# A change to a kernel

A Trainium2 kernel in raw Bass. Each change is traced through the code before it is run; then its result is given, and at the end why.

## The inputs

From the reference program:

~~~python
kernel_name = 'mk_gnn_ffn_d1_gnn_r8_8d9202'
~~~

The reference program's inputs, by name, type and shape:

~~~text
x: float32 [6250, 256]
src: int32 [206250]
dst: int32 [206250]
L0_gnn_W: float32 [256, 256]
L0_gnn_b: float32 [256]
L0_gnn_prelu_a: float32 [256]
L0_ffn_Wr: float32 [256, 8]
L0_ffn_br: float32 [8]
L0_ffn_W1: float32 [8, 256, 512]
L0_ffn_b1: float32 [8, 512]
L0_ffn_W2: float32 [8, 512, 256]
L0_ffn_b2: float32 [8, 256]
L0_ffn_gamma: float32 [256]
L0_ffn_beta: float32 [256]
~~~

## The kernel

This version passes the check below. Parts that the changes do not touch are left out, as marked.

~~~python
from contextlib import ExitStack
import concourse.bass as bass
from concourse import mybir
ALU = mybir.AluOpType
ACT = mybir.ActivationFunctionType
AXX = mybir.AxisListType.X
F32 = mybir.dt.float32
F32R = mybir.dt.float32r
BF16 = mybir.dt.bfloat16
I32 = mybir.dt.int32
U32 = mybir.dt.uint32
ds = bass.ds
P = 128
LN_EPS = 1e-5
CAPACITY_FACTOR = 1.25
TOP_K = 2
GN = 4
GROUPS = P // GN
CPG = 2
CHUNKS = GROUPS * CPG
SC = 16
STEPS = CHUNKS // SC
BPS = SC // CPG // 2
U = 9
PARTS = ((0, 3), (3, 6), (6, 9))
RANGE = 48
def edge_columns(E):
    unit = 2 * RANGE
    return -(-(-(-E // P)) // unit) * unit
def padded_edges(E):
    return P * edge_columns(E) + max(P * U, edge_columns(E))
def gnn_ffn_kernel(nc, a, out, E):
    x, src, dst, pairs = a["x"], a["src"], a["dst"], a["pairs"]
    N, D = out.shape
    NX, _, F = a["W1"].shape
    T = -(-N // P)
    REST = N - (T - 1) * P
    KD, KF = D // P, F // P
    COLS = edge_columns(E)
    EDGES = P * COLS
    KEYS = GN * T
    HSTEPS = COLS // SC
    H_MAIN = 4 * (T // 2)
    H_FIRST = HSTEPS - H_MAIN
    NRANGE = COLS // RANGE
    BATCH = P * U
    MAXB = -(-EDGES // BATCH) + 1
    BIG = float(EDGES)
    CAP = float(-(-N * CAPACITY_FACTOR // NX))
    GT = 3
    NG = (T - 1) // GT
    CF = TOP_K * KF
    assert T % 2 == 1 and T == NG * GT + 1 and NG % 2 == 0
    assert H_FIRST > 0 and H_FIRST % 2 == 0 and STEPS % 2 == 0 and CPG == 2 and 2 * KEYS <= 512 and KEYS <= 256
    x1_dram = nc.dram_tensor("x1_dram", (T * P, D), F32, kind="Internal").ap()
    starts_dram = nc.dram_tensor("starts_dram", (T, GROUPS), I32, kind="Internal").ap()
    h_table = nc.dram_tensor("h_table", (T * P, 2 * D), F32, kind="Internal").ap()
    with ExitStack() as ctx:
        def sb(name, shape, dt=F32):
            return ctx.enter_context(nc.sbuf_tensor(name, shape, dt))
        def sem(name):
            return ctx.enter_context(nc.semaphore(name))
# ... lines 63 to 76 left out
        W = sb("W", [P, KD, D])
        Wr = sb("Wr", [P, KD, NX])
        br = sb("br", [1, NX])
        below = sb("below", [P, GROUPS + 1])
        before = sb("before", [T, T])
        block_key = sb("block_key", [P, T])
        group_key = sb("group_key", [P, GROUPS, CPG])
        unsorted = sb("unsorted", [P, 1])
        deg_sb = sb("deg_sb", [P, T])
        cum = sb("cum", [T, GROUPS + 1])
        total = sb("total", [T, GROUPS + 1])
        width = sb("width", [T, GROUPS])
        crowded = sb("crowded", [T, 1])
        starts = sb("starts", [T, GROUPS + 1], I32)
        flag = sb("flag", [1, 1], I32)
        starts_row = sb("starts_row", [1, T * GROUPS], I32)
        hot_src = sb("hot_src", [P, 2, P, SC], BF16)
        hot_key = sb("hot_key", [P, 2, KEYS, SC], BF16)
        raw = sb("raw", [P, 2, CHUNKS, 2], I32)
        blk_i = sb("blk_i", [P, CHUNKS], I32)
        wide = sb("wide", [P, CHUNKS])
        place = sb("place", [P, 2, CHUNKS], BF16)
        key = sb("key", [P, 2, CHUNKS], BF16)
        mv = sb("mv", [P, T, 2])
        mvb = sb("mvb", [P, 2])
        mean = sb("mean", [P, T])
        sd = sb("sd", [P, T])
        rstd = sb("rstd", [P, T])
        shift = sb("shift", [P, T])
        stats = sb("stats", [P, T, 6])
        xin = sb("xin", [P, 2, D])
        x1 = sb("x1", [P, 2, D])
        zst = sb("zst", [P, 2, D])
        low = sb("low", [P, D])
        agg = sb("agg", [P, D])
        neg = sb("neg", [P, D])
        route = sb("route", [1, 12, NX])
        route_ix = sb("route_ix", [1, 8], U32)
        zmean = sb("zmean", [P, KD])
        wts = sb("wts", [P, TOP_K])
        b1e = sb("b1e", [P, TOP_K, KF])
        WORD = 4
        TAB_AT = nc.sbuf_usable_end - (T * 2 * D + 2 * P * T) * WORD
        TAB_AT -= TAB_AT % 64
        ADJ_AT = TAB_AT + T * 2 * D * WORD
        REGION_END = ADJ_AT + 2 * P * T * WORD
        print("ROOM", TAB_AT - nc.sbuf_base)
        assert nc.sbuf_base <= TAB_AT, (nc.sbuf_base, TAB_AT)
        def tenants(at, end=REGION_END):
            place_at = [at]
            def take(name, shape, dt=F32):
                size = 2 if dt == BF16 else WORD
                for n in shape[1:]:
                    size *= n
                t = nc.alloc_sbuf_tensor_at(name, shape, dt, offset=place_at[0])
                place_at[0] += -(-size // 64) * 64
                assert place_at[0] <= end
                return t
            return take
        tab = tenants(TAB_AT)("tab", [P, T, 2 * D], F32R)
        room = tenants(ADJ_AT)
        adj = [room(f"adj{k}", [P, P * T], F32R) for k in range(2)]
        room = tenants(TAB_AT, ADJ_AT)
        xs = room("xs", [P, T, D])
        xn = room("xn", [P, 2, D])
        xnT = room("xnT", [P, 2, D])
        dst_all = room("dst_all", [P, COLS + 1], I32)
        low_i = room("low_i", [P, COLS], I32)
        high_i = room("high_i", [P, COLS], I32)
        low7 = room("low7", [P, COLS], BF16)
        high = room("high", [P, COLS], BF16)
        falls = room("falls", [P, COLS])
        hs = tenants(ADJ_AT)("hs", [P, T, D])
        room = tenants(ADJ_AT)
        rows = room("rows", [P, U, 2 * D])
        onehot = room("onehot", [P, U, P])
        dst_gen = room("dst_gen", [P, COLS], I32)
        hit = room("hit", [P, T, NRANGE])
        cand = room("cand", [P, T, NRANGE])
        gmin, gmax, gpos = (room(n, [P, NRANGE]) for n in ("gmin", "gmax", "gpos"))
        lim = room("lim", [P, 2, T])
        span = room("span", [T, 4])
        batch_starts = room("batch_starts", [T, MAXB])
        over = room("over", [T, MAXB])
        block_node = room("block_node", [P, T])
        table = room("table", [1, 3, T], I32)
        src_ix = [room(f"src_ix{h}", [P, hi - lo], I32) for h, (lo, hi) in enumerate(PARTS)]
        dst_ix = room("dst_ix", [P, U], I32)
        dst_loc = room("dst_loc", [P, U])
        room = tenants(TAB_AT)
        W1e = room("W1e", [P, TOP_K, KD, F])
        W2e = room("W2e", [P, TOP_K, KF, D])
        W1h, W1l = (room(n, [P, TOP_K, KD, F], F32R) for n in ("W1h", "W1l"))
        W2h, W2l = (room(n, [P, TOP_K, KF, D], F32R) for n in ("W2h", "W2l"))
        zTh, zTl = (room(n, [P, 2, KD, GT * P], F32R) for n in ("zTh", "zTl"))
        gh, gl = (room(n, [P, 2, CF, GT * P], F32R) for n in ("gh", "gl"))
        gf = room("gf", [P, 2, GT * P])
        x1f, zf, zb, x1b = (room(n, [P, 2, GT, D]) for n in ("x1f", "zf", "zb", "x1b"))
        pre = room("pre", [P, GT, D])
        res = room("res", [P, 2, D])
        b2e = room("b2e", [P, TOP_K, D])
        b2w = room("b2w", [P, D])
        stf = room("stf", [P, GT, 6])
        mvf = room("mvf", [P, GT, 2])
        vare = room("vare", [P, T])
        rstdf = room("rstdf", [P, T])
        banks = [ctx.enter_context(nc.psum_tensor(f"bank{i}", [P, 512], F32)) for i in range(8)]
        h_ps, turn_ps, deg = banks[0:2], banks[2:4], banks[4]
        cum_ps, off_ps, flag_ps = banks[5], banks[6], banks[7]
        adj_ps, acc, zsum, rt_ps = banks[0:BPS], banks[4:6], banks[6], banks[7]
        lim_ps = banks[0:2]
        table_ps = [banks[2][0:1, 128 * k:128 * k + T] for k in range(3)]
        zt_ps, h1_ps, y_ps = banks[0:2], banks[2:6], banks[6:8]
        held = sem("held")
        consts = sem("consts")
        x_parts = [(0, 12), (12, 24), (24, 36), (36, T)]
        x_in = [sem(f"x_in{i}") for i in range(len(x_parts))]
        edges_in = sem("edges_in")
        weights_in = sem("weights_in")
        dve_pro = sem("dve_pro")
        sd_made = sem("sd_made")
        xn_ready = sem("xn_ready")
        xn_turned = sem("xn_turned")
        xnT_ready = sem("xnT_ready")
        h_made = sem("h_made")
        h_kept = sem("h_kept")
        ones_ready = sem("ones_ready")
        counted = sem("counted")
        deg_ready = sem("deg_ready")
        cum_made = sem("cum_made")
        off_made = sem("off_made")
        flag_ready = sem("flag_ready")
        starts_out = sem("starts_out")
        starts_in = sem("starts_in")
        hi_made = sem("hi_made")
        lo_made = sem("lo_made")
        raw_in = [sem(f"raw_in{k}") for k in range(2)]
        raw_free = sem("raw_free")
        decoded = sem("decoded")
        hot_ready = sem("hot_ready")
        bank_ready = sem("bank_ready")
        bank_kept = sem("bank_kept")
        acc_ready = sem("acc_ready")
        low_kept = sem("low_kept")
        epi = sem("epi")
        sd2_made = sem("sd2_made")
        tile_in = [sem(f"tile_in{k}") for k in range(2)]
        x1_stored = [sem(f"x1_stored{k}") for k in range(2)]
        x1_out = sem("x1_out")
        zsum_done = sem("zsum_done")
        g_dst_in = sem("g_dst_in")
        g_consts = sem("g_consts")
        g_pro = sem("g_pro")
        h_stored = sem("h_stored")
        lim_turned = sem("lim_turned")
        table_made = sem("table_made")
        table_ready = sem("table_ready")
        src_in = [sem(f"src_in{h}") for h in range(len(PARTS))]
        dst_in = sem("dst_in")
        dst_free = sem("dst_free")
        rows_in = [sem(f"rows_in{u}") for u in range(U)]
        loc_ready = sem("loc_ready")
        onehot_ready = sem("onehot_ready")
        slot_free = sem("slot_free")
        zsum_ready = sem("zsum_ready")
        rt = sem("rt")
        rt_pe = sem("rt_pe")
        rt_act = sem("rt_act")
        experts_in = sem("experts_in")
        w1_split = sem("w1_split")
        x1_in = [sem(f"x1_in{k}") for k in range(2)]
        shift_ready = sem("shift_ready")
        z_made = sem("z_made")
        prep = sem("prep")
        z_turned = sem("z_turned")
        zh_kept = sem("zh_kept")
        zl_kept = sem("zl_kept")
        h1_made = sem("h1_made")
        g_made = sem("g_made")
        gl_made = sem("gl_made")
        y_made = sem("y_made")
        norm = sem("norm")
        pow_ready = sem("pow_ready")
        done = sem("done")
        res_stored = sem("res_stored")
        res_free = sem("res_free")
        N_CONSTS = 16
        N_WEIGHTS = 16 * 7
        EPI = 9
        NORM = 4
        PREP = 2
        ROUTE_IX, ROUTE_W, ROUTE_END = 18, 23, 31
        SORTED = 6
        STATS = SORTED + 2 * T
        RSTD = STATS + 2
        DEG = RSTD + 1
        DINV = DEG + 1
        CUM = DINV + 4
        STARTS = CUM + 1
        G_LIM, G_SPAN = 9, 15
        block = ctx.enter_context(nc.Block())
        def hold(eng, semaphore, value):
            eng.wait_ge(semaphore, value)
            eng.sem_inc(held, 1)
        def tile(buf, t):
            return buf[:, ds(t, 1), :].rearrange("p o d -> p (o d)")
        def is_dense(eng):
            eng.wait_ge(flag_ready, 1)
            return eng.value_load(flag[0:1, 0:1], min_val=0, max_val=EDGES + T * GROUPS) == 0
        def block_edges(eng, d):
            return (eng.value_load(table[0:1, 0, ds(d, 1)], min_val=0, max_val=EDGES),
                    eng.value_load(table[0:1, 1, ds(d, 1)], min_val=1, max_val=MAXB),
                    eng.value_load(table[0:1, 2, ds(d, 1)], min_val=0, max_val=MAXB * T))
        @block.sync
        def _(sp):
            sp.sem_inc(res_free, 2)
            sp.dma_start(dst_all[:, 0:COLS], dst[0:EDGES].rearrange("(p c) -> p c", p=P)).then_inc(edges_in, 16)
            with nc.allow_non_contiguous_dma(reason="the edge after each partition's last, once"):
                sp.dma_start(dst_all[:, COLS:COLS + 1], dst[COLS:COLS + EDGES].rearrange("(p c) -> p c", p=P)[:, 0:1]).then_inc(edges_in, 16)
            for i, (lo, hi) in enumerate(x_parts):
                sp.dma_start(xs[:, lo:hi, :], x[lo * P:hi * P, :].rearrange("(t p) d -> p t d", p=P)).then_inc(x_in[i], 16)
            sp.dma_start(W[:, :, :], a["W"].rearrange("(k p) n -> p k n", p=P)).then_inc(weights_in, 16)
            sp.dma_start(Wr[:, :, :], a["Wr"].rearrange("(k p) n -> p k n", p=P)).then_inc(weights_in, 16)
            sp.dma_start(br[:, :], a["br"].rearrange("(o n) -> o n", o=1)).then_inc(weights_in, 16)
            for buf, name in ((bias_bc, "b"), (slope_bc, "prelu_a"), (gamma_bc, "gamma"), (beta_bc, "beta")):
                sp.dma_start(buf[:, :], a[name].rearrange("(o n) -> o n", o=1).to_broadcast([P, D])).then_inc(weights_in, 16)
            sp.wait_ge(dve_pro, STARTS)
            sp.dma_start(starts_dram[:, :], starts[:, 0:GROUPS]).then_inc(starts_out, 16)
            sp.wait_ge(starts_out, 16)
            sp.dma_start(starts_row[:, :], starts_dram.rearrange("(o t) g -> o (t g)", o=1)).then_inc(starts_in, 16)
            with sp.If(is_dense(sp)):
                sp.wait_ge(starts_in, 16)
                def load_edges(d, k):
                    hold(sp, raw_free, d + 1)
                    for g in range(GROUPS):
                        e = nc.s_assert_within(sp.value_load(starts_row[0:1, ds(d * GROUPS + g, 1)]), 0, EDGES,
                                               skip_runtime_bounds_check_because="counts of edges sum to at most all of them")
                        sp.dma_start(raw[:, k, g * CPG:(g + 1) * CPG, :],
                                     pairs[ds(e, P * CPG), :].rearrange("(p c) s -> p c s", c=CPG)).then_inc(raw_in[k], 16)
                with sp.Fori(0, T // 2) as i:
                    load_edges(i * 2, 0)
                    load_edges(i * 2 + 1, 1)
                load_edges(T - 1, 0)
            with sp.Else():
                sp.wait_ge(lo_made, T)
                sp.dma_start(dst_gen[:, :], dst[0:EDGES].rearrange("(p c) -> p c", p=P)).then_inc(g_dst_in, 16)
                sp.dma_start(h_table.rearrange("(t p) d -> p t d", p=P), tab[:, :, :].bitcast(F32)).then_inc(h_stored, 16)
                sp.wait_ge(table_ready, 1)
                with sp.Fori(0, T) as d:
                    start, n, first = block_edges(sp, d)
                    with sp.Fori(0, n) as j:
                        b = first + j
                        at = nc.s_assert_within(start + j * BATCH, 0, EDGES, skip_runtime_bounds_check_because="a block's last batch starts before its last edge")
                        def edges(t, lo, hi):
                            return t[ds(at, BATCH)].rearrange("(p u) -> p u", u=U)[:, lo:hi]
                        for h, (lo, hi) in enumerate(PARTS):
                            sp.wait_ge(slot_free, b * U + hi)
                            sp.dma_start(src_ix[h][:, :], edges(src, lo, hi)).then_inc(src_in[h], 16)
                            if h == 0:
                                sp.wait_ge(dst_free, b + 1)
                                sp.dma_start(dst_ix[:, :], edges(dst, 0, U)).then_inc(dst_in, 16)
            def load_x1(g, k, n):
                sp.dma_start(x1f[:, k, 0:n, :], x1_dram[ds(g * (GT * P), n * P), :].rearrange("(t p) d -> p t d", p=P)).then_inc(x1_in[k], 16)
            sp.wait_ge(x1_out, T + 2)
            load_x1(0, 0, GT)
            load_x1(1, 1, GT)
            sp.wait_ge(rt, ROUTE_IX)
            for k in range(TOP_K):
                e = sp.value_load(route_ix[0:1, k:k + 1], min_val=0, max_val=NX - 1)
                sp.dma_start(W1e[:, k, :, :], a["W1"][ds(e, 1), :, :].rearrange("e (k p) f -> p (e k) f", p=P)).then_inc(experts_in, 16)
                sp.dma_start(W2e[:, k, :, :], a["W2"][ds(e, 1), :, :].rearrange("e (k p) d -> p (e k) d", p=P)).then_inc(experts_in, 16)
                with nc.allow_non_contiguous_dma(reason="512 biases, once"):
                    sp.dma_start(b1e[:, k, :], a["b1"][ds(e, 1), :].rearrange("e (k p) -> p (e k)", p=P)).then_inc(experts_in, 16)
                sp.dma_start(b2e[:, k, :], a["b2"][ds(e, 1), :].to_broadcast([P, D])).then_inc(experts_in, 16)
            def store(t, kk, n):
                sp.wait_ge(done, t * 2 + (2 * GT * 2 + 2))
                sp.dma_start(out[ds(t * P, n), :], res[0:n, kk, :]).then_inc(res_stored, 16)
                sp.wait_ge(res_stored, t * 16 + 16)
                sp.sem_inc(res_free, 1)
            def next_group(g, k, n, ahead):
                if ahead:
                    sp.wait_ge(prep, g * PREP + 3 * PREP)
                    sp.wait_ge(z_made, g * GT + GT)
                    load_x1(g + 2, k, ahead)
                for m in range(n):
                    store(g * GT + m, (k * GT + m) % 2, P)
            with sp.Fori(0, NG // 2 - 1) as i:
                next_group(i * 2, 0, GT, GT)
                next_group(i * 2 + 1, 1, GT, GT)
            next_group(NG - 2, 0, GT, 1)
            next_group(NG - 1, 1, GT, 0)
            store(T - 1, 0, REST)
        @block.gpsimd
        def _(pool):
            g = nc.gpsimd
            pool.sem_inc(x1_out, 2)
            for buf, pattern, m in ((iota[:, :], [[1, P]], 0),
                                    (iota16[:, :, :], [[1, KEYS], [0, SC]], 0),
                                    (block_key[:, :], [[-P * T, T]], 0),
                                    (group_key[:, :, :], [[-KEYS, GROUPS], [0, CPG]], 0)):
                g.iota(buf, pattern, base=0, channel_multiplier=m, allow_small_or_imprecise_dtypes=True).then_inc(consts, 1)
            for buf, value in ((ident, 0.0), (ones, 1.0), (zero, 0.0), (valid, 1.0), (before, 1.0), (below, 1.0), (eps, LN_EPS), (neg_half, -0.5)):
                g.memset(buf[:, :], value).then_inc(consts, 1)
            pool.wait_ge(consts, N_CONSTS - 4)
            g.affine_select(out=ident[:, :], in_=ident[:, :], compare_op=ALU.not_equal, fill=1.0, base=0,
                            pattern=[[-1, P]], channel_multiplier=1).then_inc(consts, 1)
            g.affine_select(out=before[:, :], in_=before[:, :], compare_op=ALU.is_gt, fill=0.0, base=0,
                            pattern=[[1, T]], channel_multiplier=-1).then_inc(consts, 1)
            g.affine_select(out=below[:, :], in_=below[:, :], compare_op=ALU.is_gt, fill=0.0, base=0,
                            pattern=[[GN, GROUPS + 1]], channel_multiplier=-1).then_inc(consts, 1)
            g.affine_select(out=valid[:, T + 1:T + 2], in_=valid[:, T + 1:T + 2], compare_op=ALU.is_gt, fill=0.0, base=REST,
                            pattern=[[0, 1]], channel_multiplier=-1).then_inc(consts, 1)
            def load_tile(d, k):
                g.dma_start(xin[:, k, :], x[ds(d * P, P), :]).then_inc(tile_in[k], 16)
            def store_x1(d, k, stored):
                hold(pool, epi, d * EPI + (2 * EPI + 5))
                g.dma_start(x1_dram[ds(d * P, P), :], x1[:, k, :]).then_inc(x1_stored[k], 16)
                if stored is not None:
                    finish_x1(k, stored)
            def finish_x1(k, stored):
                hold(pool, x1_stored[k], stored)
                pool.sem_inc(x1_out, 1)
            with pool.If(is_dense(pool)):
                load_tile(0, 0)
                load_tile(1, 1)
                with pool.Fori(0, T // 2 - 1) as i:
                    for k in range(2):
                        store_x1(i * 2 + k, k, None)
                        load_tile(i * 2 + (k + 2), k)
                        finish_x1(k, i * 16 + 16)
                store_x1(T - 3, 0, None)
                load_tile(T - 1, 0)
                finish_x1(0, T // 2 * 16)
                store_x1(T - 2, 1, T // 2 * 16)
                store_x1(T - 1, 0, (T // 2 + 1) * 16)
            with pool.Else():
                pool.wait_ge(lo_made, T)
                for buf, pattern, m in ((gpos, [[RANGE, NRANGE]], COLS), (block_node, [[P, T]], 0), (batch_starts, [[BATCH, MAXB]], 0)):
                    g.iota(buf[:, :], pattern, base=0, channel_multiplier=m, allow_small_or_imprecise_dtypes=True).then_inc(g_consts, 1)
                pool.wait_ge(table_ready, 1)
                pool.wait_ge(h_stored, 16)
                with pool.Fori(0, T) as d:
                    load_tile(d, 0)
                    _, n, first = block_edges(pool, d)
                    with pool.Fori(0, n) as j:
                        b = first + j
                        for h, (lo, hi) in enumerate(PARTS):
                            pool.wait_ge(src_in[h], (b + 1) * 16)
                            for u in range(lo, hi):
                                hold(pool, slot_free, b * U + (u + 1))
                                g.indirect_dma_start(
                                    out=rows[:, u, :], out_offset=None, in_=h_table,
                                    in_offset=bass.IndirectOffsetOnAxis(ap=src_ix[h][:, u - lo:u - lo + 1], axis=0),
                                    bounds_check=T * P - 1).then_inc(rows_in[u], 16)
                    store_x1(d, 0, d * 16 + 16)
            pool.sem_inc(prep, 2 * PREP)
            def bc(row, n):
                return row[:, :].rearrange("p (o d) -> p o d", o=1).to_broadcast([P, n, D])
            def prepare(gr, k, n):
                hold(pool, done, gr * (2 * GT) + 2 * GT)
                hold(pool, z_made, gr * GT + n)
                g.tensor_tensor(zb[:, k, 0:n, :], zf[:, k, 0:n, :], bc(b2w, n), ALU.add).then_inc(prep, 1)
                g.tensor_tensor(x1b[:, k, 0:n, :], x1f[:, k, 0:n, :], bc(beta_bc, n), ALU.add).then_inc(prep, 1)
            def power(t):
                hold(pool, norm, t * NORM + 3 * NORM)
                g.tensor_tensor(rstdf[:, ds(t, 1)], vare[:, ds(t, 1)], neg_half[:, :], ALU.pow).then_inc(pow_ready, 1)
            pool.wait_ge(rt, ROUTE_END)
            prepare(0, 0, GT)
            prepare(1, 1, GT)
            with pool.Fori(0, NG // 2 - 1) as i:
                for k in range(2):
                    for m in range(GT):
                        power(i * (2 * GT) + (k * GT + m))
                    prepare(i * 2 + (k + 2), k, GT)
            for m in range(GT):
                power((NG - 2) * GT + m)
            prepare(NG, 0, 1)
            for t in range((NG - 1) * GT, T):
                power(t)
        @block.vector
        def _(dve):
            v = nc.vector
            pro = [0]
            def step(ins):
                pro[0] += 1
                ins.then_inc(dve_pro, 1)
            def settled():
                dve.wait_ge(dve_pro, pro[0])
            for k in range(2):
                v.memset(zst[:, k, :], 0.0).then_inc(zsum_done, 1)
            dve.sem_inc(raw_free, 2)
            dve.sem_inc(hot_ready, 2 * STEPS)
            dve.sem_inc(epi, 2 * EPI)
            dve.sem_inc(dst_free, 1)
            dve.sem_inc(onehot_ready, U)
            dve.sem_inc(zl_kept, KD)
            dve.sem_inc(gl_made, 2)
            dve.sem_inc(norm, 2 * NORM)
            dve.sem_inc(done, 4 * GT)
            dve.wait_ge(edges_in, 32)
            step(v.tensor_scalar(low_i[:, :], dst_all[:, 0:COLS], P - 1, None, ALU.bitwise_and))
            step(v.tensor_scalar(high_i[:, :], dst_all[:, 0:COLS], P.bit_length() - 1, None, ALU.logical_shift_right))
            step(v.tensor_tensor(falls[:, :], dst_all[:, 0:COLS], dst_all[:, 1:COLS + 1], ALU.is_gt))
            settled()
            step(v.tensor_copy(low7[:, :], low_i[:, :]))
            step(v.tensor_copy(high[:, :], high_i[:, :]))
            step(v.tensor_reduce(unsorted[:, :], falls[:, :], AXX, ALU.add))
            assert pro[0] == SORTED
            settled()
            dve.wait_ge(consts, N_CONSTS)
            v.tensor_copy(ident_r[:, :], ident[:, :]).then_inc(consts, 1)
            def one_hot(hot, values, n):
                return v.tensor_tensor(hot, iota16[:, 0:n, :], values.rearrange("p (o c) -> p o c", o=1).to_broadcast([P, n, SC]), ALU.is_equal)
            def degree_step(c, k):
                dve.wait_ge(counted, c + 1)
                one_hot(hot_src[:, k, :, :], low7[:, ds(c * SC, SC)], P).then_inc(ones_ready, 1)
                one_hot(hot_key[:, k, 0:T, :], high[:, ds(c * SC, SC)], T).then_inc(ones_ready, 1)
            with dve.Fori(0, H_FIRST // 2) as i:
                degree_step(i * 2, 0)
                degree_step(i * 2 + 1, 1)
            for i, (lo, hi) in enumerate(x_parts):
                dve.wait_ge(x_in[i], 16)
                for t in range(lo, hi):
                    step(v.bn_stats(stats[:, t, :], xs[:, t, :]))
                settled()
                for t in range(lo, hi):
                    step(v.bn_aggr(mv[:, t, :], stats[:, t, :]))
            assert pro[0] == STATS
            settled()
            dve.wait_ge(sd_made, 1)
            step(v.reciprocal(rstd[:, :], sd[:, :]))
            settled()
# ... lines 509 to 519 left out
            dve.wait_ge(cum_made, 1)
            step(v.tensor_copy(cum[:, :], cum_ps[0:T, 0:GROUPS + 1]))
            settled()
            step(v.tensor_copy(total[:, :], cum[:, GROUPS:GROUPS + 1].to_broadcast([T, GROUPS + 1])))
            step(v.tensor_tensor(width[:, :], cum[:, 1:GROUPS + 1], cum[:, 0:GROUPS], ALU.subtract))
            settled()
            step(v.tensor_scalar(width[:, :], width[:, :], float(CPG * P), None, ALU.is_gt, ALU.add, accum_out=crowded[:, :]))
            assert pro[0] == CUM
            dve.wait_ge(off_made, 1)
            step(v.tensor_tensor(starts[:, :], cum[:, :], off_ps[0:T, 0:GROUPS + 1], ALU.add))
            assert pro[0] == STARTS
            v.tensor_copy(flag[:, :], flag_ps[0:1, 0:1]).then_inc(flag_ready, 1)
            with dve.Fori(0, T) as t:
                dve.wait_ge(hi_made, t + 1)
# ... lines 534 to 550 left out
            def x1_stats(d, k, alone, loaded):
                e = d * EPI + 2 * EPI
                dve.wait_ge(epi, e + 4)
                dve.wait_ge(tile_in[k], loaded)
                dve.wait_ge(x1_out, d + (1 + alone))
                v.tensor_tensor(x1[:, k, :], xin[:, k, :], agg[:, :], ALU.add).then_inc(epi, 1)
                hold(dve, epi, e + 5)
                v.bn_stats(stats[:, 0, :], x1[:, k, :]).then_inc(epi, 1)
                hold(dve, epi, e + 6)
                v.bn_aggr(mvb[:, :], stats[:, 0, :]).then_inc(epi, 1)
            def x1_norm(d, k, alone):
                e = d * EPI + 2 * EPI
                hold(dve, sd2_made, d * 2 + 2)
                v.reciprocal(rstd[:, ds(d, 1)], sd[:, 0:1]).then_inc(epi, 1)
                dve.wait_ge(epi, e + 8)
                dve.wait_ge(zsum_done, d + (3 + alone))
                v.tensor_scalar(zst[:, k, :], x1[:, k, :], mvb[:, 0:1], rstd[:, ds(d, 1)], ALU.subtract, ALU.mult).then_inc(epi, 1)
            with dve.If(is_dense(dve)):
# ... lines 569 to 581 left out
                def hot_step(b, k, s):
                    kk, cols = s % 2, slice(s * SC, (s + 1) * SC)
                    dve.wait_ge(bank_ready, b * (STEPS * BPS) + (s + 1) * BPS)
                    one_hot(hot_src[:, kk, :, :], place[:, k, cols], P).then_inc(hot_ready, 1)
                    one_hot(hot_key[:, kk, :, :], key[:, k, cols], KEYS).then_inc(hot_ready, 1)
                def rows_of(b, k, loaded):
                    decode(b, k, loaded)
                    for s in range(STEPS):
                        hot_step(b, k, s)
                PER = 16 * GROUPS
                rows_of(0, 0, PER)
                rows_of(1, 1, PER)
                def both(b, k, turn):
                    d = b - 2
                    decode(b, k, turn * PER + PER)
                    hot_step(b, k, 0)
                    x1_sum(d, k, 0)
                    hot_step(b, k, 1)
                    x1_stats(d, k, 0, turn * 16)
                    hot_step(b, k, 2)
                    hot_step(b, k, 3)
                    x1_norm(d, k, 0)
# ... lines 604 to 611 left out
            with dve.Else():
                gs = [0]
                def gstep(ins):
                    gs[0] += 1
                    ins.then_inc(g_pro, 1)
                def gsettled():
                    dve.wait_ge(g_pro, gs[0])
                shape = [P, T, NRANGE]
                def over_blocks(r):
                    return r[:, :].rearrange("p (o g) -> p o g", o=1).to_broadcast(shape)
                node_b = block_node[:, :].rearrange("p (t o) -> p t o", o=1).to_broadcast(shape)
                dve.wait_ge(g_dst_in, 16)
# ... lines 624 to 675 left out
            def rstep(ins):
                rs[0] += 1
                ins.then_inc(rt, 1)
            def rsettled():
                dve.wait_ge(rt, rs[0])
            def row(i, n=NX):
                return route[0:1, i, 0:n]
            def softmax(out_row, in_row, n, acts):
                rstep(v.tensor_reduce(row(8, 1), in_row, AXX, ALU.max))
                rsettled()
                rstep(v.tensor_scalar(row(9, n), in_row, row(8, 1), None, ALU.subtract))
                dve.wait_ge(rt_act, acts)
                rstep(v.tensor_reduce(row(8, 1), row(10, n), AXX, ALU.add))
                rsettled()
                rstep(v.reciprocal(row(8, 1), row(8, 1)))
                rsettled()
                rstep(v.tensor_scalar(out_row, row(10, n), row(8, 1), None, ALU.mult))
                rsettled()
# ... lines 694 to 731 left out
            def split_z(g, k, n):
                for q in range(KD):
                    dve.wait_ge(zh_kept, g * KD + (KD + q + 1))
                    v.tensor_tensor(zTl[:, k, q, 0:n], zt_ps[q][:, 0:n], zTh[:, k, q, 0:n].bitcast(F32), ALU.subtract).then_inc(zl_kept, 1)
            def split_g(g, k, n):
                for c in range(CF):
                    dve.wait_ge(g_made, g * (2 * CF) + (2 * c + 10))
                    v.tensor_tensor(gl[:, k, c, 0:n], gf[:, c % 2, 0:n], gh[:, k, c, 0:n].bitcast(F32), ALU.subtract).then_inc(gl_made, 1)
# ... lines 740 to 752 left out
            def out_end(g, k, m):
                t = g * GT + m
                v.scalar_tensor_tensor(out=pre[:, m, :], in0=pre[:, m, :], scalar=mvf[:, m, 0:1], in1=gamma_bc[:, :],
                                       op0=ALU.subtract, op1=ALU.mult).then_inc(done, 1)
                dve.wait_ge(pow_ready, t + 1)
                dve.wait_ge(done, t * 2 + (4 * GT + 1))
                dve.wait_ge(prep, g * PREP + (2 * PREP + 2))
                dve.wait_ge(res_free, t + 1)
                v.scalar_tensor_tensor(out=res[:, (k * GT + m) % 2, :], in0=pre[:, m, :], scalar=rstdf[:, ds(t, 1)], in1=x1b[:, k, m, :],
                                       op0=ALU.mult, op1=ALU.add).then_inc(done, 1)
            def output(g, k, n):
                out_stats(g, k, 0)
                for m in range(1, n):
                    out_stats(g, k, m)
                    out_end(g, k, m - 1)
                out_end(g, k, n - 1)
# ... lines 769 to 794 left out
            def normalise(t, k):
                act.wait_ge(xn_turned, t + 1)
                s.activation(xn[:, k, :], tile(xs, t), ACT.Identity, scale=rstd[:, ds(t, 1)], bias=shift[:, ds(t, 1)]).then_inc(xn_ready, 1)
            def keep_xnT(t, k):
                act.wait_ge(xn_turned, t + 3)
                s.copy(xnT[:, k, :], turn_ps[k][:, 0:D]).then_inc(xnT_ready, 1)
            def keep_h(t, k):
                act.wait_ge(h_made, t + 1)
                s.copy(tile(hs, t), h_ps[k][:, 0:D]).then_inc(h_kept, 1)
# ... lines 804 to 827 left out
            def keep_low(d, k):
                act.wait_ge(acc_ready, d + 1)
                act.wait_ge(epi, d * EPI + (EPI + 1))
                s.activation(low[:, :], acc[k][:, D:2 * D], ACT.Copy, scale=dinv[:, ds(d, 1)]).then_inc(low_kept, 1)
            def deviation(d):
                act.wait_ge(epi, d * EPI + (2 * EPI + 7))
                s.copy(mean[:, ds(d, 1)], mvb[:, 0:1]).then_inc(sd2_made, 1)
                s.activation(sd[:, 0:1], mvb[:, 1:2], ACT.Sqrt, bias=eps[:, :]).then_inc(sd2_made, 1)
            with act.If(is_dense(act)):
                def keep_counts(b, k, s_):
                    for j in range(BPS):
                        act.wait_ge(bank_ready, b * (STEPS * BPS) + (s_ * BPS + j + 1 + 2 * BPS))
                        at = (s_ * BPS + j) * (2 * KEYS)
                        s.copy(adj[k][:, at:at + 2 * KEYS], adj_ps[j][:, 0:2 * KEYS]).then_inc(bank_kept, 1)
                def counts_and_end(b, k):
                    keep_low(b - 2, k)
                    for s_ in range(STEPS):
                        keep_counts(b, k, s_)
                        if s_ == 2:
                            deviation(b - 2)
# ... lines 848 to 864 left out
            def normalise_again(g, k, n, loaded):
                act.wait_ge(x1_in[k], loaded)
                act.wait_ge(z_turned, g + 1)
                act.wait_ge(prep, g * PREP + PREP)
                for m in range(n):
                    t = g * GT + m
                    s.activation(zf[:, k, m, :], x1f[:, k, m, :], ACT.Identity, scale=rstd[:, ds(t, 1)], bias=shift[:, ds(t, 1)]).then_inc(z_made, 1)
            def keep_z(g, k, n):
                act.wait_ge(z_turned, g + 3)
                for q in range(KD):
                    s.copy(zTh[:, k, q, 0:n], zt_ps[q][:, 0:n]).then_inc(zh_kept, 1)
            def gelus(g, k, n, tiles):
                for c in tiles:
                    if c == 0:
                        act.wait_ge(y_made, g * GT + GT)
                    act.wait_ge(h1_made, g * CF + (c + 1))
                    bias = b1e[:, c // KF, c % KF:c % KF + 1]
                    s.activation(gh[:, k, c, 0:n], h1_ps[c % 4][:, 0:n], ACT.Gelu, bias=bias).then_inc(g_made, 1)
                    act.wait_ge(gl_made, g * CF + (c + 1))
                    s.activation(gf[:, c % 2, 0:n], h1_ps[c % 4][:, 0:n], ACT.Gelu, bias=bias).then_inc(g_made, 1)
# ... lines 885 to 905 left out
        def _(pe):
# ... lines 907 to 915 left out
            def count(c, k):
                pe.wait_ge(ones_ready, c * 2 + 2)
                for q in range(SC):
                    last = mm(deg[:, 0:T], hot_src[:, k, :, q], hot_key[:, k, 0:T, q], start=False, stop=True, skip_group_check=True)
                last.then_inc(counted, 1)
            def turn_x(t, k):
                pe.wait_ge(xn_ready, t + 1)
                for q in range(KD):
                    last = nc.tensor.transpose(turn_ps[k][:, q * P:(q + 1) * P], xn[:, k, q * P:(q + 1) * P], ident[:, :])
                last.then_inc(xn_turned, 1)
            def make_h(t, k):
                pe.wait_ge(xnT_ready, t + 1)
                pe.wait_ge(h_kept, t + 1)
                for q in range(KD):
                    last = mm(h_ps[k][:, 0:D], xnT[:, k, q * P:(q + 1) * P], W[:, q, :], start=(q == 0), stop=(q == KD - 1))
                last.then_inc(h_made, 1)
# ... lines 932 to 945 left out
            pe.wait_ge(dve_pro, DEG)
            mm(cum_ps[0:T, 0:GROUPS + 1], deg_sb[:, :], below[:, :], start=True, stop=True).then_inc(cum_made, 1)
            pe.wait_ge(dve_pro, CUM)
            mm(flag_ps[0:1, 0:1], unsorted[:, :], ones[:, 0:1], start=True, stop=False)
            mm(flag_ps[0:1, 0:1], crowded[:, :], ones[0:T, 0:1], start=False, stop=True)
            mm(off_ps[0:T, 0:GROUPS + 1], before[:, :], total[:, :], start=True, stop=True).then_inc(off_made, 1)
            def add_loop(d, k):
                pe.wait_ge(low_kept, d + 1)
                pe.wait_ge(epi, d * EPI + 1)
                return mm(acc[k][:, :], ident_r[:, :], tile(tab, d), start=True, stop=True)
            def add_z(d, k):
                pe.wait_ge(epi, d * EPI + 3 * EPI)
                for q in range(KD):
                    last = mm(zsum[:, q:q + 1], zst[:, k, q * P:(q + 1) * P], valid[:, ds(d + 2, 1)], start=False, stop=True, skip_group_check=True)
                last.then_inc(zsum_done, 1)
# ... lines 961 to 965 left out
                def count_edges(b, s):
                    pe.wait_ge(hot_ready, b * (2 * STEPS) + (2 * s + 2 + 2 * STEPS))
                    for j in range(BPS):
                        pe.wait_ge(bank_kept, b * (STEPS * BPS) + (s * BPS + j + 1))
                        for h in range(2):
                            for c in range(CPG):
                                q = (j * 2 + h) * CPG + c
                                last = mm(adj_ps[j][:, h * KEYS:(h + 1) * KEYS], hot_src[:, s % 2, :, q], hot_key[:, s % 2, :, q],
                                          start=(c == 0), stop=(c == CPG - 1))
                        last.then_inc(bank_ready, 1)
                def add_rows(k, lo, hi):
                    nodes = adj[k][:, :].rearrange("p (n q) -> p n q", q=T)
                    for q in range(lo, hi):
                        last = mm(acc[k][:, :], nodes[:, :, q], tab[:, q, :], start=False, stop=True, skip_group_check=True)
                    if hi == T:
                        last.then_inc(acc_ready, 1)
                cuts = [T * s // STEPS for s in range(STEPS + 1)]
                def window(d, k, following):
                    for s in range(STEPS):
                        if following:
                            count_edges(d + 1, s)
                        if s == 0:
                            pe.wait_ge(bank_kept, d * (STEPS * BPS) + (STEPS * BPS + BPS))
                            add_loop(d, k)
                        add_rows(k, cuts[s], cuts[s + 1])
                        if s == 1:
                            add_z(d - 2, k)
# ... lines 993 to 1031 left out
            def turn_z(g, k, n):
                pe.wait_ge(z_made, g * GT + n)
                pe.wait_ge(zh_kept, g * KD + KD)
                pe.wait_ge(zl_kept, g * KD + KD)
                for m in range(n):
                    for q in range(KD):
                        last = nc.tensor.transpose(zt_ps[q][:, m * P:(m + 1) * P], zf[:, k, m, q * P:(q + 1) * P], ident[:, :])
                last.then_inc(z_turned, 1)
            def hidden(g, k, n):
                pe.wait_ge(zl_kept, g * KD + 2 * KD)
                for e in range(TOP_K):
                    for f in range(KF):
                        c = e * KF + f
                        pe.wait_ge(g_made, g * (2 * CF) + (2 * c + 2))
                        terms = [(w, z, q) for q in range(KD) for w, z in ((W1h, zTh), (W1h, zTl), (W1l, zTh))]
                        for i, (w, z, q) in enumerate(terms):
                            last = mm(h1_ps[c % 4][:, 0:n], w[:, e, q, f * P:(f + 1) * P], z[:, k, q, 0:n],
                                      start=(i == 0), stop=(i == len(terms) - 1))
                        last.then_inc(h1_made, 1)
            def output(g, k, n):
                pe.wait_ge(gl_made, g * CF + (CF + 2))
                for m in range(n):
                    pe.wait_ge(norm, (g * GT + m) * NORM + 1)
                    terms = [(x_, w, c) for c in range(CF) for x_, w in ((gh, W2h), (gh, W2l), (gl, W2h))]
                    for i, (x_, w, c) in enumerate(terms):
                        last = mm(y_ps[(k * GT + m) % 2][:, 0:D], x_[:, k, c, m * P:(m + 1) * P], w[:, c // KF, c % KF, :],
                                  start=(i == 0), stop=(i == len(terms) - 1))
                    last.then_inc(y_made, 1)
# ... lines 1060 to 1076 left out
INPUTS = {"x": "x", "src": "src", "dst": "dst", "L0_gnn_W": "W", "L0_gnn_b": "b", "L0_gnn_prelu_a": "prelu_a",
          "L0_ffn_Wr": "Wr", "L0_ffn_br": "br", "L0_ffn_W1": "W1", "L0_ffn_b1": "b1", "L0_ffn_W2": "W2",
          "L0_ffn_b2": "b2", "L0_ffn_gamma": "gamma", "L0_ffn_beta": "beta"}
def kernel(**inputs):
# ... lines 1081 to 1098 left out
    for short, v in laid_out.items():
        arrays[f"in_{short}"] = v
        args[short] = nc.dram_tensor(f"in_{short}", v.shape, mybir.dt.from_np(v.dtype), kind="ExternalInput").ap()
    out = nc.dram_tensor("out_0", inputs["x"].shape, F32, kind="ExternalOutput").ap()
    gnn_ffn_kernel(nc, args, out, n_edges)
    r = run_bass_kernel_spmd(nc, [arrays], core_ids=[0])
    return r.results[0]["out_0"]
~~~

## The check

Each version is built for the chip and then run in the instruction-level simulator with its race detector on. The run must end, and the outputs must be finite and agree with the reference within bounds. A version can fail by a data race, a semaphore race, a deadlock, NaN or inf, wrong values, a read of memory that it has not written, or a refusal by the build. The simulator fills memory that was never written with NaN and refuses most reads of bytes that still belong to an earlier tile.

## Change 1, to the kernel above

~~~diff
--- before.py
+++ after.py
@@ -282,7 +282,7 @@
             return buf[:, ds(t, 1), :].rearrange("p o d -> p (o d)")
         def is_dense(eng):
             eng.wait_ge(flag_ready, 1)
-            return eng.value_load(flag[0:1, 0:1], min_val=0, max_val=EDGES + T * GROUPS) == 0
+            return eng.value_load(flag[0:1, 0:1], min_val=0, max_val=EDGES + T * GROUPS) == 1
         def block_edges(eng, d):
             return (eng.value_load(table[0:1, 0, ds(d, 1)], min_val=0, max_val=EDGES),
                     eng.value_load(table[0:1, 1, ds(d, 1)], min_val=1, max_val=MAXB),
~~~

### Trace

1. One hunk, in `is_dense(eng)`. The value loaded from `flag[0:1, 0:1]` is compared with 1 instead of 0. The result steers `If`/`Else` on every engine that calls it. No buffer, bank, semaphore, shape or index changes.

2. Who writes the flag? PE sums `unsorted` over 128 partitions into `flag_ps`, then adds `crowded` with `start=False`. DVE does `v.tensor_copy(flag[:, :], flag_ps[0:1, 0:1]).then_inc(flag_ready, 1)`, converting to I32. Sorted edges with no group above `CPG * P` = 256 give 0. One fall or one crowded group gives 1, and a disordered list gives many. The reader still waits `flag_ready` at 1, so the loaded bytes are ordered.

3. Can engines disagree and deadlock? SP, Pool, DVE and ACT print `If(is_dense(...))`, all through the one edited function. PE's branch line is left out, but no second test of the flag is printed. All engines see the same word, so all take the same side.

4. Which side runs? With flag 0, the old code took dense and the new one takes `Else`. With a flag of 2 or more, both versions take `Else`. Only a flag of exactly 1 would send data to the dense path that it was not built for. That needs a single fall, or a single group over 256 edges. The inputs' values are not given, but a count of exactly 1 is a narrow case; flag 0 is the likely one.

5. Does `Else` compute the same thing for sorted edges? It derives block ranges from `dst_gen` (`hit`, `cand`, `gmin`, `gmax`), then start, batch count and first batch in `table`. Each batch of 1152 edges is gathered from `h_table` and selected by `onehot`. Sorted lists are a special case of that search. The range search itself is left out. The last batch may run past `EDGES`; `padded_edges` adds at least `P * U` = 1152 entries, and the batch starts below `EDGES`, so the DRAM reads stay inside.

6. Are the gather indices overwritten early? For b=0, SP waits `slot_free` at 3, 6, 9 and Pool at 1..9; the initial credit's line is left out. For b=1 SP waits 12 before rewriting `src_ix[0]`, so slots 0 to 2 have been consumed, hence their gathers had landed and read their indices. For b=100 the value is 903, by the same rule. `src_in[h]` has only one DMA in flight, and Pool waits `(b + 1) * 16`, the full completion that the Trainium skill's DMA page requires.

7. Is `h_table` complete before the gathers? SP stores `tab` with `h_stored`, after `lo_made` T. Pool waits `h_stored` 16 and `table_ready` 1 first. Both sides use 2*D columns of F32 bits, so the high and low parts stay intact.

8. Do `rows`, `dst_gen` and the iotas overlay live data? They share ADJ_AT with `hs`. SP and Pool both wait `lo_made` T before writing; the split reads `hs` under that count, though its lines are left out. `adj` occupies the same bytes but is used only on the other side.

9. Single-buffered tail, d=0: `load_tile(0, 0)`, DVE waits `tile_in[0]`, writes `x1[:, 0, :]`, Pool waits `epi` 23, then `finish_x1` waits `x1_stored[0]` 16 and increments `x1_out` to 3. For d=1 with `alone` = 1, DVE waits `x1_out` at 3: exactly the store of block 0. For d=T-1 it waits T+1, also exact. The next `load_tile(d, 0)` follows the `epi` wait that proves `xin` was read. With `alone` = 1 the `zsum_done` wait is d+4, one stricter than dense, matching a single `zst` slot; PE's matching add lines are left out.

10. Does the FFN phase start with the same counts? `x1_out` ends at T+2, which is SP's wait. `x1f`, `W1e` and the rest overlay `tab` and `rows` only after all blocks have been stored. `tab`'s store read finished before the first gather through `h_stored`. `epi` has EPI = 9 per block in both branches, as `deviation` and `store_x1` assume.

11. Does the run time grow out of bounds? At most `MAXB` batches per block; sorted edges give a few each, with nine gathers per batch. That is slower but finite. Semaphore totals such as `rows_in` stay in the thousands, below the dense `raw_in` totals.

12. Weighing: the edit diverts sorted input to the general path, whose printed handshakes close. The riskiest access is the reuse of `src_ix` and `rows` under `slot_free`, closed by `sp.wait_ge(slot_free, b * U + hi)` and `hold(pool, slot_free, b * U + (u + 1))`. The remaining doubt is the left-out DVE and PE parts of `Else`, and wrong values if the flag were exactly 1. The forecast is a slower run with correct output.

Verdict before the run: it passes the check (chance of passing: 80 in 100).

### Result

The version failed with a semaphore race.

~~~text
SemaphoreRace: The program ends on core 0 but no engine of the core is ordered after these semaphore increments. Wait for each on core 0 before the program ends (a plain Pool drain also waits for Pool's own DMAs):
  semaphore $122 starts_in: SP (I-124) (incremented it to 16)
~~~

## Trying a fix

The message says that the program ends with no engine ordered after the increment that brought `starts_in`, semaphore $122, to 16; it names SP at I-124. That is the DMA into `starts_row`, issued by SP before the branch, whichever side is taken. The only printed wait for it, `sp.wait_ge(starts_in, 16)`, stands inside `with sp.If(is_dense(sp)):`. With `== 1` a flag of 0 now takes `Else`, which neither reads `starts_row` nor waits for its load, so that completion is left unobserved. A repair can supply the wait on both sides. Moving it ahead of the `If` pairs it with the unconditional DMA and still orders the dense reads; a second wait in `Else` would only duplicate it. The DMAs printed inside `Else` have `g_dst_in`, `h_stored` and `src_in` waited there.

~~~diff
--- before.py
+++ after.py
@@ -305,6 +305,6 @@
             sp.wait_ge(starts_out, 16)
             sp.dma_start(starts_row[:, :], starts_dram.rearrange("(o t) g -> o (t g)", o=1)).then_inc(starts_in, 16)
+            sp.wait_ge(starts_in, 16)
             with sp.If(is_dense(sp)):
-                sp.wait_ge(starts_in, 16)
                 def load_edges(d, k):
                     hold(sp, raw_free, d + 1)
~~~

SP now waits for the full 16 of `starts_in` on either path, so an engine is ordered after that increment. The DMA was issued by SP just before and depends on nothing later, so the wait cannot deadlock, and no count or space changes. The message listed one semaphore only, and the run had reached the end of the program. The remaining risk is a wrong value in the general path, whose left-out lines could hide a second fault; that weighs little. Chance of passing: 90 in 100.

The patched version passed the check.

The run confirms the cause: with the wait ahead of the branch the check passes, though the patched version was not run on a chip. The patch cures the fault and keeps `== 1`. Keeping the old wait and adding one in `Else` would also serve. "The DMAs printed inside `Else`" is too wide: `dst_in` and `rows_in` are raised there too, with their waits not printed.

## Why change 1 failed

The rule that decides the case is the check's own, from its message: some engine must be ordered after every DMA's increment before the program ends. Before the change the checked input took the dense side, where the wait stood. Its flag is therefore 0, since any other value would have taken `Else` then too and lost the same wait.

On a chip, `Else` never reads `starts_row` in the printed lines, and the DMA is issued long before the whole feed-forward phase, so wrong output is unlikely.

The trace in hindsight. The forecast before the change was wrong. Step 4 judged it likely that the input moves to `Else`, and the later steps then checked only what `Else` and the code after it do. None listed what the dense side alone had waited for. Step 3 closed on all engines taking the same side, which excludes a split but not a wait lost with the untaken side. Following `starts_in` on the `Else` path would have shown an increment with no waiter.

Step 12 weighed only the handshakes used inside the general path and so left out `starts_in`, which is raised before the branch and stays open there. Step 11's comparison of `rows_in` with `raw_in` is unsupported, since it gives no count, and it has no bearing on this fault. Step 6 fairly called the initial `slot_free` credit a left-out line, but no increment of `slot_free` is printed either, so its reading of the counts, and the "closed by" of step 12, rest on left-out lines. The failure bears out step 4's reading that the input moves to `Else`, since the dense side would have waited for `starts_in`; the patched version's pass bears out the trace's expectation of correct output there.

To carry over. When a change flips which side of a branch the input takes, list each semaphore that a DMA increments before the branch, on the newly taken side or after it, and check that some engine is still ordered after each such increment before the program ends, for example by a wait ahead of the branch, on the newly taken side or after it, or, for Pool's own DMAs, by a plain Pool drain; a wait inside the side no longer taken is lost.
